# A change to a kernel

A Trainium2 kernel in Tile for eight cores. Each change is traced through the code before it is run; then its result is given, and at the end why.

## The inputs

From the reference program:

~~~python
kernel_name = 'mk_prb_d1_jaxref_r8_5b882e'
~~~

The reference program's inputs, by name, type and shape, before any split over the cores:

~~~text
L0_attn_x: bfloat16 [16, 256, 128]
L0_attn_Wq: bfloat16 [128, 128]
L0_attn_bq: bfloat16 [128]
L0_attn_Wk: bfloat16 [128, 128]
L0_attn_bk: bfloat16 [128]
L0_attn_Wv: bfloat16 [128, 128]
L0_attn_bv: bfloat16 [128]
L0_attn_Wo: bfloat16 [128, 128]
L0_attn_bo: bfloat16 [128]
L0_attn_phase_modulators: bfloat16 [16, 16]
L0_attn_interference_weights: bfloat16 [16]
L0_ffn_gate_w: bfloat16 [8, 128]
L0_ffn_w1: bfloat16 [8, 128, 512]
L0_ffn_b1: bfloat16 [8, 512]
L0_ffn_w2: bfloat16 [8, 512, 128]
L0_ffn_b2: bfloat16 [8, 128]
~~~

## The kernel

This version passes the check below.

~~~python
import numpy as np
import concourse.bass as bass
import concourse.tile as tile
from concourse import mybir
from concourse.masks import make_identity
DT = mybir.dt
ALU = mybir.AluOpType
ACT = mybir.ActivationFunctionType
AX = mybir.AxisListType
BF, F32, I32, I16 = DT.bfloat16, DT.float32, DT.int32, DT.int16
ALL = ("core_a", "core_b", "hbm")
NB, SEQ, EMB = 16, 256, 128
NT = NB * SEQ // 128
WL, HD, HPC = 16, 8, 2
NE, DFF, CAP = 8, 512, 640
CB = 8
CT = CB * 2
PIECES = ((0, 0, 2), (0, 2, 8), (1, 0, 8), (0, 8, 16), (1, 8, 14), (1, 14, 16))
SENDS = {3: (0, 8), 4: (8, 14), 5: (14, 16)}
SCALE = 1.0 / float(np.sqrt(HD))
SMAX = 72.0
KERR = 2.7e-18 * 1000000.0
PUMP = {0: (0, 1, 3, 5, 8, 10, 12), 1: (0, 1, 2, 4, 5, 7, 8, 10, 11)}
KR, KA, KB = 128.05771367, 2.38083855e-3, 0.47034186e-5
AHEAD = 0.0
MARGIN = 3000.0
class Paced:
    def __init__(self, eng, cost):
        self.eng, self.cost, self.t = eng, cost, 0.0
    def __getattr__(self, name):
        call = getattr(self.eng, name)
        def issue(**kw):
            self.t += self.cost(name, kw)
            return call(**kw)
        return issue
def _fast(ap):
    return ap is None or (ap.dtype in (BF, I16) and "PSUM" not in str(ap.space))
def vector_cost(name, kw):
    n = kw["out"].free_size() if "out" in kw else 0
    if name == "bn_stats":
        return 202.0
    if name == "reciprocal":
        return 65.0 + 6.25 * n
    ptr = 60.0 if any(not isinstance(kw.get(z), (int, float, type(None))) for z in ("scalar1", "scalar2", "scalar")) else 0.0
    if name == "tensor_copy":
        return 65.0 + (0.53 if kw["in_"].dtype in (BF, I16) else 1.04) * n
    if name == "tensor_scalar":
        return 65.0 + ptr + (0.294 if _fast(kw["in0"]) else 1.04) * n
    if name == "tensor_tensor":
        return 65.0 + (0.555 if _fast(kw["in0"]) and _fast(kw["in1"]) else 1.04) * n
    return 65.0 + ptr + 1.04 * n
def pool_cost(name, kw):
    n = kw["out"].free_size() if "out" in kw else 64
    if name == "tensor_scalar":
        return (90.0 + 0.93 * n) if n > 200 else 420.0
    if name == "tensor_tensor":
        return 60.0 + 1.95 * n
    return 100.0 + n
def input_shard_spec():
    return {
        "L0_attn_Wq": (None, ALL),
        "L0_attn_Wk": (None, ALL),
        "L0_attn_Wv": (None, ALL),
        "L0_attn_bq": (ALL,),
        "L0_attn_bk": (ALL,),
        "L0_attn_phase_modulators": (None, ALL),
    }
def kernel(tc, ins, outs):
    nc = tc.nc
    ins = {k: v[tuple(slice(None) for _ in v.shape)] for k, v in ins.items()}
    V, G = Paced(nc.vector, vector_cost), Paced(nc.gpsimd, pool_cost)
    S, PE = nc.scalar, nc.tensor
    x = ins["L0_attn_x"]
    out = outs[0][:, :, :]
    groups = [list(range(8))]
    with (
        tc.sbuf_pool(name="const", bufs=1) as cp,
        tc.sbuf_pool(name="work", bufs=2) as wp,
        tc.sbuf_pool(name="epool", bufs=3) as ep,
        tc.sbuf_pool(name="spool", bufs=3) as sp,
        tc.sbuf_pool(name="eoff", bufs=2) as eo,
        tc.sbuf_pool(name="xw", bufs=2) as xw,
        tc.psum_pool(name="ps_s", bufs=2) as ps_s,
        tc.psum_pool(name="ps_pv", bufs=2) as ps_pv,
        tc.psum_pool(name="ps_a", bufs=1) as ps_a,
        tc.psum_pool(name="ps_m", bufs=3) as ps_m,
    ):
        xs = cp.tile([128, NT, EMB], BF, name="xs")
        xv = x.rearrange("b (t p) e -> p (b t) e", p=128)
        wqk = cp.tile([128, 128], BF, name="wqk")
        bqk = cp.tile([128, 1], BF, name="bqk")
        wv = cp.tile([128, HPC * HD], BF, name="wv")
        pm = cp.tile([128, WL, HPC], BF, name="pm")
        iwb = cp.tile([128, WL], BF, name="iwb")
        wst = cp.tile([128, 2, HPC * HD], BF, name="wst")
        xo = cp.tile([128, 4, EMB], BF, name="xo")
        gw = cp.tile([NE, EMB], BF, name="gw")
        b1r = cp.tile([32, 128], BF, name="b1r")
        b2r = cp.tile([1, NE, EMB], BF, name="b2r")
        bvc = cp.tile([128, 1], BF, name="bvc")
        bor = cp.tile([1, EMB], BF, name="bor")
        wo = cp.tile([128, EMB], BF, name="wo")
        w1s = cp.tile([128, NE, DFF], BF, name="w1s")
        w2s = cp.tile([128, NE, 4, EMB], BF, name="w2s")
        ident = cp.tile([128, 128], BF, name="ident")
        v9 = cp.tile([128, NT, HPC, HD + 1], BF, name="v9")
        idw = cp.tile([128, WL, 128], BF, name="idw")
        hsel = cp.tile([64, HPC], BF, name="hsel")
        cnt = cp.tile([128, NE + 1], F32, name="cnt")
        flag = cp.tile([1, 1], I32, name="flag")
        nf = WL * HPC
        warm = cp.tile([1, 1], F32, name="warm")
        pmf = cp.tile([128, nf], F32, name="pmf")
        ki = cp.tile([128, nf], I32, name="ki")
        kf = cp.tile([128, nf], F32, name="kf")
        k2 = cp.tile([128, nf], F32, name="k2")
        sn = cp.tile([128, nf], F32, name="sn")
        scl = cp.tile([128, nf], F32, name="scl")
        scb = cp.tile([128, nf], F32, name="scb")
        iw16 = cp.tile([128, WL], F32, name="iw16")
        def rest_of_loads():
            for a, b in ((4, 10), (10, 16), (16, 24), (24, 32)):
                nc.sync.dma_start(out=xs[:, a:b, :], in_=xv[:, a:b, :])
            nc.sync.dma_start(out=gw[:], in_=ins["L0_ffn_gate_w"])
            nc.sync.dma_start(out=b1r[:], in_=ins["L0_ffn_b1"].rearrange("e (j f) -> (e j) f", f=128))
            nc.sync.dma_start(out=b2r[:], in_=ins["L0_ffn_b2"].unsqueeze(0))
            nc.sync.dma_start(out=bvc[:], in_=ins["L0_attn_bv"].unsqueeze(1))
            nc.sync.dma_start(out=bor[:], in_=ins["L0_attn_bo"].unsqueeze(0))
            nc.sync.dma_start(out=wo[:], in_=ins["L0_attn_Wo"])
            nc.sync.dma_start(out=w1s[:], in_=ins["L0_ffn_w1"].rearrange("e d f -> d e f"))
            for e in range(NE):
                nc.sync.dma_start(out=w2s[:, e], in_=ins["L0_ffn_w2"][e].rearrange("(j p) d -> p j d", p=128))
        def constants():
            nc.sync.dma_start(out=xs[:, 0:4, :], in_=xv[:, 0:4, :])
            nc.scalar.dma_start(out=pm[:], in_=ins["L0_attn_phase_modulators"].unsqueeze(0).broadcast_to([128, WL, HPC]))
            for j, nm in enumerate(("L0_attn_Wq", "L0_attn_Wk")):
                nc.sync.dma_start(out=wst[:, j], in_=ins[nm])
            nc.vector.memset(warm[:], 0.0)
            S.activation(out=warm[:], in_=warm[:], func=ACT.Sin)
            nc.vector.memset(bqk[:], 0.0)
            for j, nm in enumerate(("L0_attn_bq", "L0_attn_bk")):
                for h in range(HPC):
                    nc.sync.dma_start(out=bqk[64 * j + 32 * h : 64 * j + 32 * h + HD, :],
                                      in_=ins[nm][h * HD : (h + 1) * HD].unsqueeze(1))
            nc.sync.dma_start(out=wv[:], in_=ins["L0_attn_Wv"])
            nc.sync.dma_start(out=iwb[:], in_=ins["L0_attn_interference_weights"].unsqueeze(0).broadcast_to([128, WL]))
            nc.gpsimd.memset(wqk[:], 0.0)
            make_identity(nc, ident[:])
            G.tensor_copy(out=pmf[:].rearrange("p (h w) -> p w h", h=HPC), in_=pm[:])
            G.tensor_scalar(out=ki[:], in0=pmf[:], scalar1=float(1 / np.pi), scalar2=None, op0=ALU.mult)
            G.tensor_copy(out=kf[:], in_=ki[:])
            for c in (3.140625, float(np.pi - 3.140625)):
                G.tensor_scalar(out=k2[:], in0=kf[:], scalar1=c, scalar2=None, op0=ALU.mult)
                G.tensor_tensor(out=pmf[:], in0=pmf[:], in1=k2[:], op=ALU.subtract)
            S.activation(out=sn[:], in_=pmf[:], func=ACT.Sin)
            S.activation(out=warm[:], in_=warm[:], func=ACT.Exp)
            for j in range(2):
                G.tensor_copy(out=wqk[:, 64 * j : 64 * j + 64].rearrange("p (h c) -> p h c", h=2)[:, :, 0:HD],
                              in_=wst[:, j].rearrange("p (h d) -> p h d", h=HPC))
            G.tensor_tensor(out=sn[:], in0=sn[:], in1=sn[:], op=ALU.mult)
            G.tensor_scalar(out=scl[:], in0=sn[:], scalar1=-SCALE, scalar2=SCALE, op0=ALU.mult, op1=ALU.add)
            G.tensor_scalar(out=scb[:], in0=scl[:], scalar1=float(128.0 / np.log(2.0)), scalar2=None, op0=ALU.mult)
            nc.gpsimd.memset(v9[:], 1.0)
            nc.gpsimd.memset(hsel[:], 0.0)
            for h in range(HPC):
                nc.gpsimd.memset(hsel[32 * h : 32 * h + 32, h : h + 1], 1.0)
            G.tensor_scalar(out=iw16[:], in0=iwb[:], scalar1=1.0 / WL, scalar2=None, op0=ALU.mult)
        def ln_stats(src, n, tag):
            st = wp.tile([128, n, 6], F32, name="st" + tag)
            for t in range(n):
                V.bn_stats(out=st[:, t, :], in_=src[:, t, :])
            sm = wp.tile([128, n], F32, name="sm" + tag)
            V.tensor_tensor(out=sm[:], in0=st[:, :, 1], in1=st[:, :, 4], op=ALU.add)
            df = wp.tile([128, n], F32, name="df" + tag)
            V.tensor_tensor(out=df[:], in0=st[:, :, 1], in1=st[:, :, 4], op=ALU.subtract)
            vs = wp.tile([128, n], F32, name="vs" + tag)
            V.tensor_tensor(out=vs[:], in0=st[:, :, 2], in1=st[:, :, 5], op=ALU.add)
            V.tensor_tensor(out=df[:], in0=df[:], in1=df[:], op=ALU.mult)
            V.scalar_tensor_tensor(out=vs[:], in0=df[:], scalar=32.0, in1=vs[:], op0=ALU.mult, op1=ALU.add)
            V.tensor_scalar(out=vs[:], in0=vs[:], scalar1=1.0 / 128, scalar2=1e-5, op0=ALU.mult, op1=ALU.add)
            yi = wp.tile([128, n], I32, name="yi" + tag)
            V.tensor_scalar(out=yi[:], in0=vs[:].bitcast(I32), scalar1=1, scalar2=None, op0=ALU.arith_shift_right)
            V.tensor_scalar(out=yi[:], in0=yi[:], scalar1=-1.0, scalar2=float(0x5F3759DF), op0=ALU.mult, op1=ALU.add)
            rs = wp.tile([128, n], F32, name="rs" + tag)
            y = yi[:].bitcast(F32)
            for it in range(3):
                t = wp.tile([128, n], F32, name="nt" + tag)
                V.scalar_tensor_tensor(out=t[:], in0=y, scalar=-0.5, in1=y, op0=ALU.mult, op1=ALU.mult)
                V.tensor_tensor(out=t[:], in0=t[:], in1=vs[:], op=ALU.mult)
                V.scalar_tensor_tensor(out=rs[:], in0=t[:], scalar=1.5, in1=y, op0=ALU.add, op1=ALU.mult)
                y = rs[:]
            nm = wp.tile([128, n], F32, name="nm" + tag)
            V.scalar_tensor_tensor(out=nm[:], in0=sm[:], scalar=-0.5, in1=rs[:], op0=ALU.mult, op1=ALU.mult)
            return sm, rs, nm
        qT = cp.tile([64, NT * 128], BF, name="qT")
        kT = cp.tile([64, NT * 128], BF, name="kT")
        ssb = {}
        traced = set()
        def scores(g, h, first=False):
            for b in (g // 2, g // 2 + 1):
                key = (h, b // CB)
                if key not in ssb:
                    ssb[key] = sp.tile([128, CB, 2, SEQ], F32, name="s")
                ps = ps_s.tile([128, 2, SEQ], F32, name="ps")
                for kt in range(2):
                    PE.matmul(ps[:, kt], lhsT=kT[32 * h : 32 * h + HD, (2 * b + kt) * 128 : (2 * b + kt + 1) * 128],
                              rhs=qT[32 * h : 32 * h + HD, b * SEQ : (b + 1) * SEQ], start=True, stop=True)
                if first:
                    V.tensor_copy(out=ssb[key][:, b % CB, 0], in_=ps[:, 0])
                    S.copy(out=ssb[key][:, b % CB, 1], in_=ps[:, 1])
                else:
                    V.tensor_copy(out=ssb[key][:, b % CB], in_=ps[:])
                traced.add((h, b))
        def qkv(g, rs, nm, i0, first=False):
            xn = wp.tile([128, 4, EMB], BF, name="xn")
            for t in range(4):
                i = i0 + t
                if first and t % 2:
                    S.activation(out=xn[:, t, :], in_=xs[:, g + t, :], func=ACT.Identity, scale=rs[:, i : i + 1],
                                 bias=nm[:, i : i + 1])
                else:
                    (V if first else G).tensor_scalar(out=xn[:, t, :], in0=xs[:, g + t, :], scalar1=rs[:, i : i + 1],
                                                      scalar2=nm[:, i : i + 1], op0=ALU.mult, op1=ALU.add)
            pt = ps_m.tile([128, 512], BF, name="mm")
            for t in range(4):
                PE.transpose(pt[:, 128 * t : 128 * t + 128], xn[:, t, :], ident[:])
            xnT = wp.tile([128, 512], BF, name="xnT")
            V.tensor_copy(out=xnT[:], in_=pt[:])
            pq = ps_m.tile([128, 512], F32, name="mm")
            PE.matmul(pq[:], lhsT=wqk[:], rhs=xnT[:], start=True, stop=True)
            for o in ((0, 256), (256, 512)) if first else ((0, 512),):
                cols = slice(g * 128 + o[0], g * 128 + o[1])
                V.tensor_scalar(out=qT[:, cols], in0=pq[0:64, o[0] : o[1]], scalar1=bqk[0:64, :], scalar2=None, op0=ALU.add)
                if first:
                    S.activation(out=kT[:, cols], in_=pq[64:128, o[0] : o[1]], func=ACT.Identity, bias=bqk[64:128, :])
                else:
                    V.tensor_scalar(out=kT[:, cols], in0=pq[64:128, :], scalar1=bqk[64:128, :], scalar2=None, op0=ALU.add)
            scores(g, 0, first)
            pvv = ps_m.tile([128, 4, HPC, HD], F32, name="mm")
            for t in range(4):
                PE.matmul(pvv[:, t], lhsT=xnT[:, t * 128 : (t + 1) * 128], rhs=wv[:], start=True, stop=True)
            V.tensor_copy(out=v9[:, g : g + 4, :, 0:HD], in_=pvv[:])
        nrm = cp.tile([128, NT, 2, HPC], F32, name="nrm")
        def norms(g):
            cols = slice(g * 128, g * 128 + 512)
            sq = wp.tile([64, 2, 512], BF, name="ge")
            G.tensor_tensor(out=sq[:, 0], in0=qT[:, cols], in1=qT[:, cols], op=ALU.mult)
            G.tensor_tensor(out=sq[:, 1], in0=kT[:, cols], in1=kT[:, cols], op=ALU.mult)
            pn = ps_m.tile([128, 4, 2, HPC], F32, name="mm")
            for t in range(4):
                for j in range(2):
                    PE.matmul(pn[:, t, j], lhsT=sq[:, j, 128 * t : 128 * t + 128], rhs=hsel[:], start=True, stop=True)
            V.tensor_copy(out=nrm[:, g : g + 4], in_=pn[:])
        def check_range():
            nb16 = cp.tile([128, NT * 2 * HPC], BF, name="nb16")
            V.tensor_scalar(out=nb16[:], in0=nrm[:].rearrange("p t j h -> p (t j h)"), scalar1=1.01, scalar2=None, op0=ALU.mult)
            pn = ps_m.tile([128, 128], BF, name="mm")
            PE.transpose(pn[:], nb16[:], ident[:])
            nmx = cp.tile([128, 1], BF, name="nmx")
            V.tensor_reduce(out=nmx[:], in_=pn[:], axis=AX.X, op=ALU.max)
            pr1 = ps_m.tile([1, 128], BF, name="mm")
            PE.transpose(pr1[:], nmx[:], ident[:])
            bm = cp.tile([1, NB, 2, HPC], F32, name="bm")
            pv4 = pr1[:].rearrange("p (b t j) -> p b t j", b=NB, t=2)
            row = cp.tile([1, NB, 2, 2 * HPC], F32, name="nrow")
            V.tensor_copy(out=row[:], in_=pv4)
            V.tensor_tensor(out=bm[:].rearrange("p b j h -> p b (j h)"), in0=row[:, :, 0], in1=row[:, :, 1], op=ALU.max)
            bp = cp.tile([1, NB, HPC], F32, name="bp")
            V.tensor_tensor(out=bp[:], in0=bm[:, :, 0], in1=bm[:, :, 1], op=ALU.mult)
            ok = cp.tile([1, NB, HPC], F32, name="okr")
            V.tensor_scalar(out=ok[:], in0=bp[:], scalar1=(SMAX / SCALE) ** 2, scalar2=None, op0=ALU.is_le)
            okm = cp.tile([1, 1], F32, name="okm")
            V.tensor_reduce(out=okm[:], in_=ok[:].rearrange("p b h -> p (b h)"), axis=AX.X, op=ALU.min)
            nc.vector.memset(cnt[:, NE : NE + 1], 0.0)
            V.tensor_scalar(out=cnt[0:1, NE : NE + 1], in0=okm[:], scalar1=-1.0, scalar2=1.0, op0=ALU.mult, op1=ALU.add)
        def prologue():
            _, rs, nm = ln_stats(xs[:, 4:16, :], 12, "_b")
            yield
            for g in (4, 8, 12):
                qkv(g, rs, nm, g - 4)
                yield
            for g in (0, 4, 8):
                scores(g, 1)
                yield
            scores(12, 1)
            _, rs, nm = ln_stats(xs[:, 16:32, :], 16, "_c")
            yield
            for g in (16, 20, 24, 28):
                qkv(g, rs, nm, g - 16)
                yield
            for g in (16, 20, 24, 28):
                scores(g, 1)
                yield
        base = cp.tile([128, 4, EMB], BF, name="base")
        base_all = cp.tile([128, 8, 4, EMB], BF, name="base_all")
        def moe():
            onesb = cp.tile([128, 128], BF, name="onesb")
            nc.gpsimd.memset(onesb[:], 1.0)
            tri = cp.tile([128, 128], BF, name="tri")
            nc.gpsimd.memset(tri[:], 1.0)
            nc.gpsimd.affine_select(out=tri[:], in_=tri[:], compare_op=ALU.is_ge, fill=0.0, base=0,
                            pattern=[[1, 128]], channel_multiplier=-1)
            lt = cp.tile([128, 8, 8], F32, name="lt")
            nc.gpsimd.memset(lt[:], 1.0)
            nc.gpsimd.affine_select(out=lt[:], in_=lt[:], compare_op=ALU.is_gt, fill=0.0, base=0,
                            pattern=[[1, 8], [-1, 8]], channel_multiplier=0)
            sel = cp.tile([128, 8], F32, name="sel")
            G.tensor_copy(out=sel[:].unsqueeze(1), in_=lt[:, bass.ds(pid, 1), :])
            ewt = cp.tile([128, NE], F32, name="ewt")
            nc.gpsimd.iota(ewt[:], pattern=[[-1, NE]], base=NE, channel_multiplier=0, allow_small_or_imprecise_dtypes=True)
            siw = cp.tile([128, 1], F32, name="siw")
            V.tensor_reduce(out=siw[:], in_=iw16[:], axis=AX.X, op=ALU.add)
            sm, rs, nm = ln_stats(xo[:], 4, "_o")
            xno = wp.tile([128, 4, EMB], BF, name="xn")
            for t in range(4):
                G.tensor_scalar(out=xno[:, t, :], in0=xo[:, t, :], scalar1=rs[:, t : t + 1],
                                scalar2=nm[:, t : t + 1], op0=ALU.mult, op1=ALU.add)
            yield
            for g in range(0, NT, 8):
                norms(g)
                norms(g + 4)
                yield
            check_range()
            yield
            pg = ps_m.tile([128, 512], BF, name="mm")
            PE.transpose(pg[:, 0:NE], gw[:], ident[0:NE, 0:NE])
            PE.transpose(pg[:, 128:160], b1r[:], ident[0:32, 0:32])
            gT = cp.tile([128, NE], BF, name="gT")
            V.tensor_copy(out=gT[:], in_=pg[:, 0:NE])
            b1s = cp.tile([128, 32], F32, name="b1s")
            V.tensor_copy(out=b1s[:], in_=pg[:, 128:160])
            pt = ps_m.tile([128, 512], BF, name="mm")
            for t in range(4):
                PE.transpose(pt[:, 128 * t : 128 * t + 128], xo[:, t, :], ident[:])
            xoT = cp.tile([128, 512], BF, name="xoT")
            V.tensor_copy(out=xoT[:], in_=pt[:])
            pt2 = ps_m.tile([128, 512], BF, name="mm")
            for t in range(4):
                PE.transpose(pt2[:, 128 * t : 128 * t + 128], xno[:, t, :], ident[:])
            xnoT = cp.tile([128, 512], BF, name="xnoT")
            V.tensor_copy(out=xnoT[:], in_=pt2[:])
            yield
            pl = ps_m.tile([128, 5, NE], F32, name="mm")
            for t in range(4):
                PE.matmul(pl[:, t], lhsT=xoT[:, 128 * t : 128 * t + 128], rhs=gT[:], start=True, stop=True)
            PE.matmul(pl[:, 4], lhsT=onesb[:], rhs=gT[:], start=True, stop=True)
            gs = cp.tile([128, NE], F32, name="gs")
            V.tensor_scalar(out=gs[:], in0=pl[:, 4], scalar1=-0.5, scalar2=None, op0=ALU.mult)
            lgt = cp.tile([128, 4, NE], F32, name="lgt")
            for t in range(4):
                V.scalar_tensor_tensor(out=lgt[:, t], in0=gs[:], scalar=sm[:, t : t + 1], in1=pl[:, t], op0=ALU.mult, op1=ALU.add)
            V.tensor_tensor(out=lgt[:], in0=lgt[:], in1=rs[:].unsqueeze(2).broadcast_to([128, 4, NE]), op=ALU.mult)
            mx = cp.tile([128, 4], F32, name="mx")
            V.tensor_reduce(out=mx[:], in_=lgt[:], axis=AX.X, op=ALU.max)
            V.tensor_tensor(out=lgt[:], in0=lgt[:], in1=mx[:].unsqueeze(2).broadcast_to([128, 4, NE]), op=ALU.subtract)
            mk = cp.tile([128, 4, NE], F32, name="mk")
            V.scalar_tensor_tensor(out=mk[:], in0=lgt[:], scalar=0.0, in1=ewt[:].unsqueeze(1).broadcast_to([128, 4, NE]),
                                   op0=ALU.is_equal, op1=ALU.mult)
            fm = cp.tile([128, 4], F32, name="fm")
            V.tensor_reduce(out=fm[:], in_=mk[:], axis=AX.X, op=ALU.max)
            mkb = cp.tile([128, 4, NE], BF, name="mkb")
            V.tensor_tensor(out=mkb[:], in0=mk[:], in1=fm[:].unsqueeze(2).broadcast_to([128, 4, NE]), op=ALU.is_equal)
            for _ in range(2):
                yield
            ex = cp.tile([128, 4, NE], F32, name="ex")
            S.activation(out=ex[:], in_=lgt[:], func=ACT.Exp)
            zz = cp.tile([128, 4], F32, name="zz")
            V.tensor_reduce(out=zz[:], in_=ex[:], axis=AX.X, op=ALU.add)
            pr = cp.tile([128, 4], F32, name="pr")
            V.reciprocal(out=pr[:], in_=zz[:])
            yield
            pc = ps_m.tile([128, 5, NE], F32, name="mm")
            for t in range(4):
                PE.matmul(pc[:, 4], lhsT=onesb[:], rhs=mkb[:, t], start=(t == 0), stop=(t == 3))
            for t in range(4):
                for t2 in range(t + 1):
                    PE.matmul(pc[:, t], lhsT=(tri if t2 == t else onesb)[:], rhs=mkb[:, t2], start=(t2 == 0), stop=(t2 == t))
            V.tensor_copy(out=cnt[:, 0:NE], in_=pc[:, 4])
            rk = cp.tile([128, 4, NE], F32, name="rk")
            V.tensor_copy(out=rk[:], in_=pc[:, 0:4])
            cnt_all = cp.tile([128, 8, NE + 1], F32, name="cnt_all")
            with tc.collective(replica_groups=groups, shared_outs=[cnt_all[:]], sems=1) as cc:
                inc = cc.remote_dma_broadcast_einops(cnt_all[:], cnt[:], remote_sem=cc.sems[0], repeat="R p f -> S p R f")
                cc.wait_inc(cc.sems[0], inc, acquire=[cnt_all[:]])
            yield
            off = cp.tile([128, 8, NE], F32, name="off")
            for _ in range(3):
                yield
            V.tensor_reduce(out=flag[:], in_=cnt_all[0:1, :, NE], axis=AX.X, op=ALU.max)
            V.tensor_tensor(out=off[:], in0=cnt_all[:, :, 0:NE], in1=sel[:].unsqueeze(2).broadcast_to([128, 8, NE]), op=ALU.mult)
            offs = cp.tile([128, NE], F32, name="offs")
            V.tensor_reduce(out=offs[:], in_=off[:].rearrange("p r e -> p e r"), axis=AX.X, op=ALU.add)
            V.tensor_tensor(out=rk[:], in0=rk[:], in1=offs[:].unsqueeze(1).broadcast_to([128, 4, NE]), op=ALU.add)
            gate = cp.tile([128, 4, NE], F32, name="gate")
            V.scalar_tensor_tensor(out=gate[:], in0=rk[:], scalar=CAP + 0.5, in1=mkb[:], op0=ALU.is_lt, op1=ALU.mult)
            V.tensor_tensor(out=gate[:], in0=gate[:], in1=pr[:].unsqueeze(2).broadcast_to([128, 4, NE]), op=ALU.mult)
            bvr = cp.tile([128, 128], BF, name="bvr")
            V.tensor_scalar(out=bvr[:], in0=onesb[:], scalar1=bvc[:], scalar2=None, op0=ALU.mult)
            pb = ps_m.tile([128, 2, EMB], F32, name="mm")
            PE.matmul(pb[:, 0], lhsT=bvr[:], rhs=wo[:], start=True, stop=True)
            PE.matmul(pb[:, 1], lhsT=onesb[0:1, :], rhs=bor[:], start=True, stop=True)
            crow = cp.tile([128, EMB], F32, name="crow")
            V.tensor_scalar(out=crow[:], in0=pb[:, 0], scalar1=siw[:], scalar2=None, op0=ALU.mult)
            V.tensor_tensor(out=crow[:], in0=crow[:], in1=pb[:, 1], op=ALU.add)
            acc = cp.tile([128, 4, EMB], F32, name="macc")
            G.tensor_tensor(out=acc[:], in0=xo[:], in1=crow[:].unsqueeze(1).broadcast_to([128, 4, EMB]), op=ALU.add)
            yield
            for e in range(NE):
                hts = []
                for j in range(4):
                    ph = ps_m.tile([128, 512], F32, name="mm")
                    PE.matmul(ph[:], lhsT=w1s[:, e, 128 * j : 128 * j + 128], rhs=xnoT[:], start=True, stop=True)
                    ht = wp.tile([128, 512], BF, name=f"ht{j}")
                    V.tensor_scalar(out=ht[:], in0=ph[:], scalar1=b1s[:, 4 * e + j : 4 * e + j + 1], scalar2=0.0,
                                    op0=ALU.add, op1=ALU.max)
                    hts.append(ht)
                    if j == 1:
                        yield
                yield
                py = ps_m.tile([128, 4, EMB], F32, name="mm")
                PE.matmul(py[:], lhsT=onesb[0:1, :], rhs=b2r[:, e, :].unsqueeze(1).broadcast_to([1, 4, EMB]), start=True, stop=False)
                for t in range(4):
                    for j in range(4):
                        PE.matmul(py[:, t], lhsT=hts[j][:, 128 * t : 128 * t + 128], rhs=w2s[:, e, j], start=False,
                                  stop=(t == 3 and j == 3))
                ge = wp.tile([128, 4, EMB], F32, name="ge")
                V.tensor_tensor(out=ge[:], in0=py[:], in1=gate[:, :, e : e + 1].broadcast_to([128, 4, EMB]), op=ALU.mult)
                G.tensor_tensor(out=(base if e == NE - 1 else acc)[:], in0=ge[:], in1=acc[:], op=ALU.add)
                yield
            with tc.collective(replica_groups=groups, shared_outs=[base_all[:]], sems=1) as cc:
                inc = cc.remote_dma_broadcast_einops(base_all[:], base[:], remote_sem=cc.sems[0], repeat="R p t f -> S p R t f")
                cc.wait_inc(cc.sems[0], inc, acquire=[base_all[:]])
            yield
        comb = cp.tile([128, NT, HPC, HD], BF, name="comb")
        ov = out.rearrange("b (t p) e -> p (b t) e", p=128)
        bav = base_all[:].rearrange("p r t e -> p (r t) e")
        def finish(b0, b1):
            n = 2 * (b1 - b0)
            cTA = cp.tile([128, 2, CT * 128], BF, name="xs")
            cT, cA = cTA[0:16, 0, 0 : n * 128], cTA[:, 1, 0 : n * 128]
            for g in range(0, n, 4):
                pt = ps_m.tile([16, 512], BF, name="mm")
                for t in range(4):
                    PE.transpose(pt[:, 128 * t : 128 * t + 128], comb[:, 2 * b0 + g + t].rearrange("p h d -> p (h d)"), ident[:])
                V.tensor_copy(out=cT[:, g * 128 : (g + 4) * 128], in_=pt[:])
            with tc.collective(replica_groups=groups, shared_outs=[cA], sems=1) as cc:
                inc = cc.remote_dma_broadcast_einops(cA, cT, remote_sem=cc.sems[0], repeat="R p f -> S (R p) f")
                cc.wait_inc(cc.sems[0], inc, acquire=[cA])
            for _ in range(4):
                yield
            for _ in mit:
                pass
            for g in range(0, n, 4):
                po = ps_m.tile([128, 4, EMB], F32, name="mm")
                for t in range(4):
                    PE.matmul(po[:, t], lhsT=cA[:, (g + t) * 128 : (g + t + 1) * 128], rhs=wo[:], start=True, stop=True)
                ot = wp.tile([128, 4, EMB], BF, name="ot")
                V.tensor_tensor(out=ot[:], in0=po[:], in1=bav[:, 2 * b0 + g : 2 * b0 + g + 4, :], op=ALU.add)
                nc.sync.dma_start(out=ov[:, 2 * b0 + g : 2 * b0 + g + 4, :], in_=ot[:])
                yield
        ET = mybir.EngineType
        with tc.manual_schedule(engines={ET.DVE, ET.Pool, ET.Activation, ET.PE, ET.SP}):
            constants()
            _, rs0, nm0 = ln_stats(xs[:, 0:4, :], 4, "_a")
            rest_of_loads()
            qkv(0, rs0, nm0, 0, True)
            pid = nc.gpsimd.partition_id()
            for w in range(WL):
                G.tensor_scalar(out=idw[:, w], in0=ident[:], scalar1=iw16[:, w : w + 1], scalar2=0.0, op0=ALU.mult, op1=ALU.add)
            nc.gpsimd.dma_start(out=xo[:], in_=x[bass.ds(pid * 2, 2), :, :].rearrange("b (t p) e -> p (b t) e", p=128))
        tc.no_sync_barrier()
        pit, mit, fit = prologue(), moe(), iter(())
        unit = [187.0 + 0.833 * (b1 - b0) * 2 * SEQ for _, b0, b1 in PIECES]
        lo, hi = [0] * len(PIECES), [WL] * len(PIECES)
        ready = [[] for _ in PIECES]
        making = [0] * len(PIECES)
        held = 0
        cur, act = 0, 0.0
        def choose():
            t = max(V.t, G.t, act)
            for i in range(max(cur, 1), min(cur + 2, len(PIECES))):
                h, b0, b1 = PIECES[i]
                if not all((h, b) in traced for b in range(b0, b1)) or hi[i] - lo[i] < 2:
                    continue
                need = 3.0 * (b1 - b0) * 2 * SEQ + MARGIN
                if i > cur or t + need < act + (hi[i] - lo[i] - 2) * unit[i]:
                    return i
            return None
        def offload():
            nonlocal held
            todo = []
            def start():
                nonlocal held
                if not todo:
                    i = choose() if held < 2 else None
                    if i is None:
                        return None
                    h, b0, b1 = PIECES[i]
                    nb = b1 - b0
                    hb = nb if nb <= 4 else nb // 2
                    hi[i] -= 1
                    making[i] += 1
                    held += 1
                    E = eo.tile([128, CB, 2, SEQ], BF, name="Eo")
                    todo.extend((i, hi[i], E, c, hb, c + hb >= nb) for c in range(0, nb, hb))
                i, w, E, c, hb, last = todo.pop(0)
                h, b0, b1 = PIECES[i]
                n = E[:, c : c + hb].bitcast(I16)
                col = h * WL + w
                o = b0 % CB + c
                G.tensor_scalar(out=n, in0=ssb[(h, b0 // CB)][:, o : o + hb], scalar1=scb[:, col : col + 1],
                                scalar2=127.0 * 128.0, op0=ALU.mult, op1=ALU.add)
                return i, w, E, hb, n, last
            nxt = None
            while True:
                nxt = nxt or start()
                if nxt is None:
                    yield False
                    continue
                i, w, E, hb, n, last = nxt
                m = xw.tile([128, CB // 2, 2, SEQ], I16, name="m")[:, 0:hb]
                t = xw.tile([128, CB // 2, 2, SEQ], BF, name="t")[:, 0:hb]
                g = xw.tile([128, CB // 2, 2, SEQ], BF, name="g")[:, 0:hb]
                V.tensor_scalar(out=m, in0=n, scalar1=127, scalar2=None, op0=ALU.bitwise_and)
                (G if G.t < V.t else V).tensor_scalar(out=t, in0=m, scalar1=1.0, scalar2=-KR, op0=ALU.mult, op1=ALU.add)
                (G if G.t < V.t + 2000.0 else V).tensor_scalar(out=g, in0=m, scalar1=KB, scalar2=KA, op0=ALU.mult, op1=ALU.add)
                yield True
                nxt = start()
                V.tensor_tensor(out=t, in0=t, in1=m, op=ALU.mult)
                yield True
                V.tensor_tensor(out=t, in0=t, in1=g, op=ALU.mult)
                yield True
                V.tensor_tensor(out=n, in0=n, in1=t, op=ALU.add)
                if last:
                    making[i] -= 1
                    ready[i].append((max(V.t, G.t), w, E))
                yield True
        oit = offload()
        V.t = G.t = 0.0
        for cur, (h, b0, b1) in enumerate(PIECES):
            nb = b1 - b0
            n2 = 2 * nb
            gsz = min(8, 512 // (n2 * 9))
            accp = ps_a.tile([128, CT * HD], F32, name="accp")[:, 0 : n2 * HD]
            s_ap = ssb[(h, b0 // CB)][:, b0 % CB : b0 % CB + nb]
            group, pv = [], None
            def slot(k, w, E):
                nonlocal pv
                j = k % gsz
                gn = min(gsz, WL - (k - j))
                if j == 0:
                    pv = ps_pv.tile([128, gn * n2, HD + 1], F32, name="pv")
                    group.clear()
                group.append(w)
                for b in range(nb):
                    for qt in range(2):
                        for kt in range(2):
                            PE.matmul(pv[:, j * n2 + 2 * b + qt], lhsT=E[:, b, kt, 128 * qt : 128 * qt + 128],
                                      rhs=v9[:, 2 * (b0 + b) + kt, h, :], start=(kt == 0), stop=(kt == 1))
                if j == gn - 1:
                    r = wp.tile([128, 56], F32, name="r")[:, 0 : gn * n2]
                    V.reciprocal(out=r, in_=pv[:, :, HD])
                    p = wp.tile([128, 56, HD], BF, name="p")[:, 0 : gn * n2]
                    V.tensor_tensor(out=p, in0=pv[:, :, 0:HD], in1=r.unsqueeze(2).broadcast_to([128, gn * n2, HD]), op=ALU.mult)
                    for z, wz in enumerate(group):
                        PE.matmul(accp, lhsT=idw[:, wz], rhs=p[:, z * n2 : (z + 1) * n2].rearrange("p t d -> p (t d)"),
                                  start=(k - j + z == 0), stop=(k - j + z == WL - 1))
                if k in PUMP.get(cur, ()):
                    next(pit)
                elif cur:
                    next(mit, None)
                next(fit, None)
            k = 0
            while k < WL:
                if lo[cur] < hi[cur]:
                    w = lo[cur]
                    lo[cur] += 1
                    E = ep.tile([128, CB, 2, SEQ], BF, name="E")
                    S.activation(out=E[:, 0:nb], in_=s_ap, func=ACT.Exp, scale=scl[:, h * WL + w : h * WL + w + 1])
                    V.t, G.t = max(V.t, act), max(G.t, act)
                    act += unit[cur]
                    slot(k, w, E)
                    k += 1
                    while V.t < act + AHEAD and next(oit):
                        pass
                else:
                    while not ready[cur]:
                        assert making[cur] and next(oit)
                while ready[cur] and (ready[cur][0][0] + MARGIN < act or lo[cur] == hi[cur]):
                    _, w, E = ready[cur].pop(0)
                    held -= 1
                    slot(k, w, E)
                    k += 1
            V.tensor_copy(out=comb[:, 2 * b0 : 2 * b1, h, :], in_=accp.rearrange("p (t d) -> p t d", d=HD))
            if cur in SENDS:
                fit = finish(*SENDS[cur])
                next(fit)
                if cur == 5:
                    for _ in fit:
                        pass
        fv = nc.values_load(flag[0:1, 0:1], min_val=0, max_val=1)
        with tc.If(fv != 0):
            with tc.For_i(0, NB, 1) as b:
                zs = cp.tile([128, HPC, 2, SEQ], F32, name="w2s")
                zqk = cp.tile([HD, HPC, 2, SEQ], BF, name="w1s")
                sb, ac = {}, {}
                for h in range(HPC):
                    zq, zk = zqk[:, h, 0], zqk[:, h, 1]
                    V.tensor_copy(out=zq, in_=qT[32 * h : 32 * h + HD, bass.ds(b * SEQ, SEQ)])
                    V.tensor_copy(out=zk, in_=kT[32 * h : 32 * h + HD, bass.ds(b * SEQ, SEQ)])
                    for qt in range(2):
                        ps = ps_s.tile([128, 2, SEQ], F32, name="ps")
                        PE.matmul(ps[:, 0], lhsT=zq[:, 128 * qt : 128 * qt + 128], rhs=zk, start=True, stop=True)
                        sb[h, qt] = zs[:, h, qt]
                        V.tensor_copy(out=sb[h, qt], in_=ps[:, 0])
                        ac[h, qt] = cp.tile([128, HD], F32, name=f"za{h}{qt}")
                        nc.vector.memset(ac[h, qt][:], 0.0)
                with tc.For_i(0, WL, 1) as w:
                    for h in range(HPC):
                        for qt in range(2):
                            def zt(name, dt=F32, n=SEQ):
                                return wp.tile([128, n], dt, name=name)
                            t, u, kq = zt("ge"), zt("ht0"), zt("ht1", I32)
                            V.tensor_scalar(out=t[:], in0=sb[h, qt], scalar1=scl[:, bass.ds(w + h * WL, 1)], scalar2=None, op0=ALU.mult)
                            V.tensor_tensor(out=u[:], in0=t[:], in1=t[:], op=ALU.mult)
                            V.tensor_scalar(out=u[:], in0=u[:], scalar1=KERR, scalar2=None, op0=ALU.mult)
                            V.tensor_scalar(out=kq[:], in0=u[:], scalar1=float(0.5 / np.pi), scalar2=None, op0=ALU.mult)
                            kf2 = zt("ht2")
                            V.tensor_copy(out=kf2[:], in_=kq[:])
                            for c in (6.28125, float(2 * np.pi - 6.28125)):
                                V.scalar_tensor_tensor(out=u[:], in0=kf2[:], scalar=-c, in1=u[:], op0=ALU.mult, op1=ALU.add)
                            S.activation(out=u[:], in_=u[:], func=ACT.Sin, scale=0.5)
                            V.tensor_tensor(out=u[:], in0=u[:], in1=u[:], op=ALU.mult)
                            V.tensor_scalar(out=u[:], in0=u[:], scalar1=-2.0, scalar2=1.0, op0=ALU.mult, op1=ALU.add)
                            V.tensor_tensor(out=t[:], in0=t[:], in1=u[:], op=ALU.mult)
                            mxw = zt("r", F32, 1)
                            V.tensor_reduce(out=mxw[:], in_=t[:], axis=AX.X, op=ALU.max)
                            V.tensor_scalar(out=mxw[:], in0=mxw[:], scalar1=-1.0, scalar2=None, op0=ALU.mult)
                            e = zt("ht3", BF)
                            S.activation(out=e[:], in_=t[:], func=ACT.Exp, bias=mxw[:])
                            pe2 = ps_m.tile([128, 2, 128], BF, name="mm")
                            for kt in range(2):
                                PE.transpose(pe2[:, kt], e[:, 128 * kt : 128 * kt + 128], ident[:])
                            eT = wp.tile([128, 2, 128], BF, name="p")
                            V.tensor_copy(out=eT[:], in_=pe2[:])
                            pvz = ps_pv.tile([128, HD + 1], F32, name="pv")
                            for kt in range(2):
                                PE.matmul(pvz[:], lhsT=eT[:, kt], rhs=v9[:, bass.ds(b * 2 + kt, 1), h, :], start=(kt == 0), stop=(kt == 1))
                            rz = zt("r", F32, 1)
                            V.reciprocal(out=rz[:], in_=pvz[:, HD : HD + 1])
                            V.tensor_tensor(out=rz[:], in0=rz[:], in1=iw16[:, bass.ds(w, 1)], op=ALU.mult)
                            V.scalar_tensor_tensor(out=ac[h, qt][:], in0=pvz[:, 0:HD], scalar=rz[:], in1=ac[h, qt][:],
                                                   op0=ALU.mult, op1=ALU.add)
                for h in range(HPC):
                    for qt in range(2):
                        V.tensor_copy(out=comb[:, bass.ds(b * 2 + qt, 1), h, :], in_=ac[h, qt][:].unsqueeze(1))
            for z in ((0, 8), (8, 16)):
                for _ in finish(*z):
                    pass
~~~

## The check

Each version is built for the chip and then run in the instruction-level simulator with its race detector on. The run must end, and the outputs must be finite and agree with the reference within bounds. A version can fail by a data race, a semaphore race, a deadlock, NaN or inf, wrong values, a read of memory that it has not written, or a refusal by the build. The simulator fills memory that was never written with NaN and refuses most reads of bytes that still belong to an earlier tile. Tile gives a tile its slot at its first write; tiles of one tag take their slots in the order in which the code first writes them, while other ready work may be reordered; a deadlock over slots is found when the kernel is built.

## Change 1, to the kernel above

~~~diff
--- before.py
+++ after.py
@@ -20,7 +20,7 @@
 SCALE = 1.0 / float(np.sqrt(HD))
 SMAX = 72.0
 KERR = 2.7e-18 * 1000000.0
-PUMP = {0: (0, 1, 3, 5, 8, 10, 12), 1: (0, 1, 2, 4, 5, 7, 8, 10, 11)}
+PUMP = {0: (0, 1, 3, 5, 8, 10, 12), 1: (0, 2, 4, 6, 8), 2: (1, 3, 5, 7)}
 KR, KA, KB = 128.05771367, 2.38083855e-3, 0.47034186e-5
 AHEAD = 0.0
 MARGIN = 3000.0
@@ -244,12 +244,13 @@
         def norms(g):
             cols = slice(g * 128, g * 128 + 512)
             sq = wp.tile([64, 2, 512], BF, name="ge")
-            G.tensor_tensor(out=sq[:, 0], in0=qT[:, cols], in1=qT[:, cols], op=ALU.mult)
-            G.tensor_tensor(out=sq[:, 1], in0=kT[:, cols], in1=kT[:, cols], op=ALU.mult)
+            V.tensor_tensor(out=sq[:, 0], in0=qT[:, cols], in1=qT[:, cols], op=ALU.mult)
+            V.tensor_tensor(out=sq[:, 1], in0=kT[:, cols], in1=kT[:, cols], op=ALU.mult)
             pn = ps_m.tile([128, 4, 2, HPC], F32, name="mm")
             for t in range(4):
                 for j in range(2):
                     PE.matmul(pn[:, t, j], lhsT=sq[:, j, 128 * t : 128 * t + 128], rhs=hsel[:], start=True, stop=True)
+            yield
             V.tensor_copy(out=nrm[:, g : g + 4], in_=pn[:])
         def check_range():
             nb16 = cp.tile([128, NT * 2 * HPC], BF, name="nb16")
@@ -317,9 +318,13 @@
                                 scalar2=nm[:, t : t + 1], op0=ALU.mult, op1=ALU.add)
             yield
             for g in range(0, NT, 8):
-                norms(g)
-                norms(g + 4)
-                yield
+                two = norms(g), norms(g + 4)
+                for z in two:
+                    next(z)
+                yield
+                for z in two:
+                    next(z, None)
+            yield
             check_range()
             yield
             pg = ps_m.tile([128, 512], BF, name="mm")
~~~

### Trace

1. The diff, hunk by hunk.
 - `PUMP`: piece 1 advances `pit` at k = 0, 2, 4, 6, 8, and piece 2 at k = 1, 3, 5, 7. This moves the tracing of `qkv` and `scores` relative to `moe` (tags "mm", "xn", "s"; `qT`, `kT`).
 - `norms`: two squares move from `G` to `V`. A `yield` before the copy to `nrm` makes it a generator (tags "ge", "mm").
 - `moe`: two generators are started, `moe` yields, then both are finished. One more `yield` follows before `check_range()`.

2. Does `pit` still run far enough, and never past its end?
 - Yields of `prologue`: 1 (stats b), 3 qkv (4), 3 scores (7), scores 12 with stats c (8), qkv 16/20/24/28 (12), scores 16 to 28 for head 1 (16).
 - Pumps: 7 + 5 + 4 = 16; before, 7 + 9 = 16. `next(pit)` has no default, but the sixteenth call ends at the sixteenth yield, so no StopIteration arises.

3. Is each score block traced before its piece reads it?
 - Piece 1 (head 0, b 2..8) needs qkv 4, 8, 12, which are pumps 2 to 4 in piece 0.
 - Piece 2 (head 1, b 0..8) needs `scores(12, 1)`, which is pump 8 at piece 1, k=0.
 - Piece 3 (head 0, b 8..16) needs qkv 28, pump 12 at piece 1, k=8.
 - Piece 4 evaluates `ssb[(1, 1)]` at its start; pump 13 creates it at piece 2, k=1, and pump 16 fills b 14, 15 at k=7.
 - For offloaded units `choose` tests `(h, b) in traced` and looks no further than `cur + 1`, so an early read of (1, 1) cannot be picked.

4. Does the fourth "s" tile fit in three slots? First-write order stays (0,0), (1,0), (0,1), (1,1). Tile (1,1) takes a freed slot, which is (0,0)'s once pieces 0 and 1 have read it. It is now first traced in piece 2, after all those reads; before, it was traced in the middle of piece 1. The pressure falls.

5. Does `norms` read `qT` or `kT` columns before `qkv` is traced? In piece 1 the non-pump k are 1, 3, 5, 7, 9, 10, 11, and so on.
 - k=1: moe constants, `xno`.
 - k=2: qkv16. k=3: norms 0 and 4 start.
 - k=4: qkv20. k=5: 0 and 4 finish, 8 and 12 start.
 - k=6: qkv24. k=7: 8 and 12 finish, 16 and 20 start; their columns were traced at k=2 and k=4.
 - k=8: qkv28. k=9: 16 and 20 finish, 24 and 28 start; their columns come from k=6 and k=8.
 - k=10: 24 and 28 finish. k=11: `check_range`.
 The margin for 28 is a single slot, but it holds.

6. Is `nrm` complete when `check_range` reads it? Each finish is `next(z, None)`, which runs `V.tensor_copy(out=nrm[:, g : g + 4], in_=pn[:])` and ends the generator, with the default absorbing the stop. The last pair finishes after the in-loop yield, at k=10. Eight copies of four columns cover all 32 tiles.

7. Can "mm" (three slots) deadlock with two `pn` tiles held over a yield? The order at k=3 to 5 is pn0, pn4, then qkv20's pt, pq, pvv, then pn8, pn12.
 - If pn0 and pn4 hold two slots, pt takes the third and frees it after the `xnT` copy; pq and pvv can follow through that slot.
 - Should pq instead wait for pn0, the release needs only the `nrm` copy. That copy depends on pn0's matmuls and on nothing in qkv20. It is traced later on the Vector engine, but this code lies outside `tc.manual_schedule`, so ready work may be moved ahead.
 - No edge leads from the `nrm` copy back to pq, hence no cycle.

8. `xno` holds one of two "xn" slots from k=1 until `PE.transpose(pt2...` two calls after `norms` ends, at k=12. Now qkv16, 20, 24 and 28 all come in between; before, only qkv24 and qkv28 did. Could one of them need `xno`'s slot?
 - Under a strict rotation qkv20's xn would take `xno`'s slot and wait for pt2. Tag order puts pt2's "mm" write after qkv20's, so that would be a cycle.
 - Slots, however, come from a pool of free ones: qkv16's xn is released after its four transposes, and qkv20 takes that slot. Each following xn does the same.
 - The earlier arrangement (qkv20, `xno`, qkv24, qkv28) would meet the same cycle at qkv28 under rotation, and it is known to build. The worry is answered by free-slot allocation.

9. "ge" has two slots: sq0 and sq4, both read only by matmuls issued before the yield. sq8 waits for those matmuls, which wait on nothing later. Expert `ge` tiles come much later.

10. Are the Vector squares legal? `in0` and `in1` are the same bf16 SBUF slice from partition 0, so both inputs start in one quadrant; the hang the Trainium skill describes for two SBUF inputs in different quadrants cannot arise. Output `sq` is bf16 in SBUF on 64 partitions. Unused rows of `qT` and `kT` come from zeroed `wqk` columns and zeroed `bqk`, so no NaN enters. `vector_cost` finds `out`, `in0` and `in1` by keyword.

11. Lower `G.t` and higher `V.t` change how many units are offloaded and which engine takes `t` and `g`. Both choices were already open. `held < 2` matches the two "Eo" slots, and each w is taken once through `lo` or `hi`. The assert holds: while `making[cur]` is positive, a chunk is in flight or in `todo`. The accuracy effect on the average over 16 w should stay small, though the printed lines give no bound.

12. Collectives. `moe` now has 41 yields instead of 40. Calls through piece 2 are 11 + 12 = 23, as before (7 + 16); piece 3 brings 39. `base_all` is sent at piece 4, k=1 instead of k=0, still after the first comb send. `finish` drains `mit` at its fifth step (k=3), before reading `bav`. Tracing is the same on all cores, so the order agrees. `flag` is still written inside `moe`, long before `values_load`.

13. Weighing. No read precedes its writer, the held `pn` tiles are released by work that depends on nothing behind them, and for `xno` the other "xn" slot is left to the `qkv` tiles behind it (step 8). The riskiest access is the pair of `pn` banks kept open across a `qkv`; it closes because `V.tensor_copy(out=nrm...` needs only earlier matmuls and a third "mm" slot remains. The remaining risk is a slot deadlock at the build, followed by a small error shift from different offloading. The forecast is a pass.

Verdict before the run: it passes the check (chance of passing: 85 in 100).

### Result

The version passed the check.

## Why change 1 passed

A near version read memory that it had not written, or went out of bounds:

~~~text
concourse.bass_interp.WorkerFailure: Worker process crashed during simulation: 1 (exit code 1), 2 (exit code 1), 3 (exit code 1), 4 (exit code 1), 5 (exit code 1), 6 (exit code 1), 7 (exit code 1), 8 (exit code 1)
Worker 1 raised RuntimeError: Attempt to read data for sbuf tensor nrm_157 (id: 39) accessed memory that's partially uninitialized
(The other workers' errors are in this exception's `raised`, and on stderr.)
~~~

From that version to this one:

~~~diff
--- before.py
+++ after.py
@@ -319,6 +319,10 @@
             yield
             for g in range(0, NT, 8):
-                for _ in zip(norms(g), norms(g + 4)):
-                    yield
+                two = norms(g), norms(g + 4)
+                for z in two:
+                    next(z)
+                yield
+                for z in two:
+                    next(z, None)
             yield
             check_range()
~~~

The place most easily broken is the second half of each pair of `norms` generators. `norms` now stops at its `yield` before `V.tensor_copy(out=nrm[:, g : g + 4], in_=pn[:])`, so a generator that is never resumed leaves four tiles of `nrm` unwritten. Here `for z in two: next(z, None)` resumes both; the default absorbs each StopIteration. Eight copies of four tiles fill all 32 before `check_range()` reads the whole of `nrm`.

The near version used `for _ in zip(norms(g), norms(g + 4)):`. On its second round `zip` resumes the first generator, which copies and ends; `zip` then stops without touching the second. The copies for g = 4, 12, 20 and 28 are never traced, so 16 of 32 tiles stay unwritten. The message names `nrm_157` as "partially uninitialized", which fits; the only line that reads `nrm` is the `nb16` line in `check_range`.

The deciding rule is Python's: `zip` ends at the first exhausted argument. The check's refusal of unwritten reads comes from the message.

The columns squared also exist in time: qkv28 is traced at k=8 of piece 1 and its `norms` at k=9. The pass shows that the held "mm" and "xn" slots built; it settles nothing about a chip, which is not run.

The trace in hindsight. The forecast was right. Step 6 decided it: it tied `next(z, None)` to the copy and counted eight copies over 32 tiles, exactly what the near version breaks. Step 13 ranked the held `pn` banks as the riskiest access, while the near run shows the unfinished second generator as the likelier break; step 6 had closed that.

Steps 7 and 8 leaned on how the builder reorders ready work and hands out free slots, and step 11 admitted that no printed line bounds the error from a changed offload. The pass settles these for this build and this simulated input: no slot deadlock, values within bounds.

To carry over. When a helper that writes a buffer becomes a generator with its write after the `yield`, check that every instance is resumed to its end before the buffer is read; driving a pair with `zip` leaves the second one unfinished.
